# A change to a kernel

A Trainium2 kernel in raw Bass. Each change is traced through the code before it is run; then its result is given, and at the end why.

## The inputs

From the reference program:

~~~python
kernel_name = 'mk_gnn_resnorm_d2_gnn_r8_466ef2'
~~~

The reference program's inputs, by name, type and shape:

~~~text
x: float32 [6250, 512]
src: int32 [106250]
dst: int32 [106250]
L0_gnn_W_l: float32 [512, 512]
L0_gnn_b_l: float32 [512]
L0_gnn_W_r: float32 [512, 512]
L1_gnn_W_self: float32 [512, 512]
L1_gnn_b_self: float32 [512]
L1_gnn_W_neigh: float32 [512, 512]
L1_gnn_b_neigh: float32 [512]
L1_gnn_ln_gamma: float32 [512]
L1_gnn_ln_beta: float32 [512]
~~~

## The kernel

This version passes the check below. Parts that the changes do not touch are left out, as marked.

~~~python
import concourse.bass as bass
from concourse import mybir
from contextlib import ExitStack
P = 128
def gnn_two_layers(nc, x, src, dst, w_l_t, b_l, w_r_t, w_self_t, b_self, w_neigh_t, b_neigh, gamma, beta, out):
    f32, f16, bf16, i32 = mybir.dt.float32, mybir.dt.float16, mybir.dt.bfloat16, mybir.dt.int32
    ALU, ACT, AX = mybir.AluOpType, mybir.ActivationFunctionType, mybir.AxisListType
    ds = bass.ds
    N, D = x.shape
    E = src.shape[0]
    T = -(-N // P)
    LAST = N - (T - 1) * P
    KC = D // P
    U = 16
    H = U // 2
    EC = -(-(-(-E // P)) // U) * U
    EFULL, EREST = E // EC, E - E // EC * EC
    GROUP = (2, 1)
    GROUPS = [-(-(-(-E // (P * g)) + T - 1) * g // U) * U // g for g in GROUP]
    assert all((E + T * (P * g - 1)) // (P * g) <= n for n, g in zip(GROUPS, GROUP))
    CHUNKS = [n * g for n, g in zip(GROUPS, GROUP)]
    WIN = P * GROUP[0]
    NWIN = -(-E // WIN)
    WB = 4
    WP = NWIN // WB
    WREST = E - (NWIN - 1) * WIN
    assert WB * WP == NWIN and GROUPS[0] <= 512 and NWIN + T - 1 <= GROUPS[0]
    CW = max(CHUNKS)
    EPS = 1e-5
    GB = 8
    SB = 8
    PB = 4
    TW = 2 * D + 4
    XS = 14
    HS = 10
    assert D ** 0.5 * 2 ** HS < 65504
    BATCH = 7
    NOWHERE = 8191
# ... lines 39 to 41 left out
    with ctx:
        def sb(name, shape, dt):
            return ctx.enter_context(nc.sbuf_tensor(name, shape, dt))
        def sem(name):
            return ctx.enter_context(nc.semaphore(name))
# ... lines 47 to 55 left out
        flat = sb("flat", [P, 6 * EC], f32)
# ... lines 57 to 85 left out
        MB = PB
        RB = 3
        HC = EC // 2
        MARK = 2.0 ** 18
# ... lines 90 to 107 left out
        HB = 4
        PAIR = [0, 1, 2] * 5 + [1]
        assert len(PAIR) == U
        def pair_before(k):
            return next(d for d in range(1, U + 1) if PAIR[(k - d) % U] == PAIR[k])
        acc = sb("acc", [P, T, D + 1], f32)
        rdeg = sb("rdeg", [P, T], f32)
        has = sb("has", [P, T], f32)
# ... lines 116 to 121 left out
        PICK = 2 * KC * D // P
        vec = [where[:, :, :].bitcast(f32).rearrange("p a c -> p (a c)")[:, k * D:(k + 1) * D] for k in range(3)]
        vec += [edges[:, :, :].bitcast(f32).rearrange("p a c -> p (a c)")[:, k * D:(k + 1) * D] for k in range(2)]
        OB = 4
        plain = rows[:, :, :].rearrange("p b w -> p (b w)")
        own = plain[:, 0:2 * OB * D].bitcast(f32).rearrange("p (b d) -> p b d", b=OB)
# ... lines 128 to 130 left out
        mean_nb = flat[:, 0:2 * D].rearrange("p (b d) -> p b d", b=2)
        t_nb = flat[:, 2 * D:4 * D].rearrange("p (b d) -> p b d", b=2)
        t_own = flat[:, 4 * D:6 * D].rearrange("p (b d) -> p b d", b=2)
        r, y = flat[:, 6 * D:7 * D], flat[:, 7 * D:8 * D]
        hin, uout, h_t = (flat[:, k * D:(k + 1) * D] for k in (8, 7, 0))
        part_t = flat[:, 0:2 * D].rearrange("p (b d) -> p b d", b=2)
        rr = [flat[:, 2 * D:3 * D], spot[:, :, :].rearrange("p a c -> p (a c)").bitcast(f32)]
        yy = [flat[:, 3 * D:4 * D], flat[:, 4 * D:5 * D], apart[:, :, :].rearrange("p a c -> p (a c)").bitcast(f32),
              onehot[:, :, :].rearrange("p a c -> p (a c)").bitcast(f32)]
        hb = flat[:, 5 * D:7 * D].rearrange("p (b d) -> p b d", b=2)
        assert 9 * D <= 6 * EC
        u_in = [a[:, 0:D] if a.dtype == f32 else a[:, 0:D].bitcast(f32) for a in (g_loc[0], g_idx[0], g_loc[1], g_idx[1])]
        sum_a, nm_a, sq_a, sd_a, rs_a = (sb(f"{n}_a", [P, OB], f32) for n in ("sum", "nm", "sq", "sd", "rs"))
        sum_b, nm_b, sq_b, sd_b, rs_b, nb_b = (sb(f"{n}_b", [P, OB], f32) for n in ("sum", "nm", "sq", "sd", "rs", "nb"))
        st = sb("st", [P, 6], f32)
        mv = sb("mv", [P, 2], f32)
        sd = sb("sd", [P, 1], f32)
        rs = sb("rs", [P, 1], f32)
        ps = ctx.enter_context(nc.psum_tensor("ps", [P, 8, 512], f32))
        tables = [nc.dram_tensor(f"table{l}", [T * P, TW], f16, kind="Internal").ap() for l in range(2)]
        h_dram = nc.dram_tensor("h_scratch", [T * P, D], f32, kind="Internal").ap()
        u_dram = nc.dram_tensor("u_scratch", [T * P, D], f32, kind="Internal").ap()
        s_pad = sem("s_pad")
        s_edges = sem("s_edges")
        s_wins = sem("s_wins")
        s_vec = sem("s_vec")
        s_x = [sem(f"s_x{k}") for k in range(5)]
        s_iota = sem("s_iota")
        s_sel = sem("s_sel")
        s_const = sem("s_const")
        s_w = sem("s_w")
        v = sem("v")
# ... lines 163 to 188 left out
        s_deg = sem("s_deg")
        s_own = [sem(f"s_own{k}") for k in range(OB)]
# ... lines 191 to 198 left out
        s_res = sem("s_res")
        s_st = [sem(f"s_st{k}") for k in range(2)]
        s_lin = sem("s_lin")
        s_ltr = sem("s_ltr")
        s_ltc = sem("s_ltc")
        s_lproj = sem("s_lproj")
        s_lev = sem("s_lev")
        s_lst = sem("s_lst")
        s_uin = [sem(f"s_uin{k}") for k in range(OB)]
        s_ub = sem("s_ub")
        s_bb = sem("s_bb")
        s_hb = sem("s_hb")
        s_y = sem("s_y")
        s_sum = sem("s_sum")
        s_na = sem("s_na")
        s_nm = sem("s_nm")
        s_sqa = sem("s_sqa")
        s_sqb = sem("s_sqb")
        s_ra = sem("s_ra")
        s_rb = sem("s_rb")
        s_y1 = sem("s_y1")
        s_da = sem("s_da")
        s_db = sem("s_db")
        s_nb = sem("s_nb")
# ... lines 223 to 228 left out
        XG = 12
        def chunk0(layer):
            return layer * CHUNKS[0]
        def group0(layer):
            return layer * GROUPS[0]
        def slot_tiles(slots, k):
            return (T - 1 - k) // slots + 1
        def stored(layer, t, k):
            n = (t - k) // 2 + 1
            return 32 * n if layer == 0 else 32 * slot_tiles(2, k) + 16 * n
        def loaded(layer, t, k):
            return 16 * (layer * slot_tiles(OB, k) + (t - k) // OB + 1)
        def over_tiles(eng, body):
            for t in range(OB):
                body(t, t)
            with eng.Fori(1, T // OB - 1) as i:
                for k in range(OB):
                    body(OB * i + k, k)
            for t in range(T // OB * OB - OB, T):
                body(t, t % OB)
        def mod2(t, k):
            return k % 2
        FULL16 = EFULL // 16 * 16
        @block.sync
        def _(sp):
# ... lines 254 to 276 left out
            for layer in range(2):
# ... lines 278 to 280 left out
                else:
                    sp.wait_ge(lists[1]["placed"], EC)
                    for n, a in enumerate((b_l, b_self, b_neigh, gamma, beta)):
                        sp.dma_start(vec[n], a.rearrange("(o d) -> o d", o=1).to_broadcast([P, D])).then_inc(s_vec, 16)
                sp.dma_start(w_a[:], wa.rearrange("(k p) n -> p k n", p=P)).then_inc(s_w, 16)
                sp.dma_start(w_b[:], wb.rearrange("(k p) n -> p k n", p=P)).then_inc(s_w, 16)
                source = (x, h_dram)[layer]
                target = (h_dram, out)[layer]
                def load(t, k, n=P):
                    sp.dma_start(own[0:n, k, :], source[ds(t * P, n), :] if not isinstance(t, int)
                                 else source[t * P:t * P + n, :]).then_inc(s_own[k], 16)
                    if layer == 1:
                        sp.dma_start(u_in[k], u_dram[ds(t * P, P), :] if not isinstance(t, int)
                                     else u_dram[t * P:t * P + P, :]).then_inc(s_uin[k], 16)
                def tile(t, k):
                    rows_of = (lambda a: a[t * P:t * P + n, :]) if isinstance(t, int) else (lambda a: a[ds(t * P, n), :])
                    if layer == 0:
                        n = P
                        sp.wait_ge(s_res, t + 1)
                        sp.dma_start(rows_of(target), res[:, k % 2, :]).then_inc(s_st[k % 2], 16)
                        sp.dma_start(rows_of(tables[1]), res_tab[:, k % 2, :]).then_inc(s_st[k % 2], 16)
                    else:
                        n = LAST if isinstance(t, int) and t == T - 1 else P
                        if not isinstance(t, int) or t + OB < T:
                            sp.wait_ge(s_y, t + 1)
                            load(t + OB, k)
                        sp.wait_ge(s_out, t + 1)
                        sp.dma_start(rows_of(target), res[0:n, k % 2, :]).then_inc(s_st[k % 2], 16)
                        return
                    if not isinstance(t, int) or t + OB < T:
                        last = isinstance(t, int) and t + OB == T - 1
                        load(t + OB, k, LAST if last else P)
                if layer == 1:
                    for k in range(2):
                        sp.wait_ge(s_st[k], stored(0, T - 1 - (T - 1 - k) % 2, k))
                    def side(t):
                        sp.dma_start(hin, h_dram[t * P:t * P + P, :] if isinstance(t, int)
                                     else h_dram[ds(t * P, P), :]).then_inc(s_lin, 16)
                    def side_store(t):
                        sp.wait_ge(s_lev, t + 1)
                        sp.dma_start(u_dram[t * P:t * P + P, :] if isinstance(t, int)
                                     else u_dram[ds(t * P, P), :], uout).then_inc(s_lst, 16)
                    side(0)
                    with sp.Fori(1, T) as t:
                        sp.wait_ge(s_ltr, t)
                        side(t)
                        side_store(t - 1)
                    side_store(T - 1)
                    sp.wait_ge(s_lst, 16 * T)
                sp.wait_ge(s_mm, chunk0(layer) + CHUNKS[layer])
                for t in range(OB):
                    load(t, t)
                over_tiles(sp, tile)
            for k in range(2):
                sp.wait_ge(s_st[k], stored(1, T - 1 - (T - 1 - k) % 2, k))
        @block.gpsimd
        def _(pool):
            nc.gpsimd.iota(iota_node[:], pattern=[[1, P]], base=0, channel_multiplier=0,
                           allow_small_or_imprecise_dtypes=True).then_inc(s_iota, 1)
            nc.gpsimd.iota(iota_chunk[:], pattern=[[1, CW]], base=0, channel_multiplier=0,
                           allow_small_or_imprecise_dtypes=True).then_inc(s_iota, 1)
            nc.gpsimd.iota(iota_bin[:], pattern=[[1, T]], base=0, channel_multiplier=0,
                           allow_small_or_imprecise_dtypes=True).then_inc(s_iota, 1)
            nc.gpsimd.memset(tri[:], 1.0).then_inc(s_sel, 1)
            nc.gpsimd.memset(ident[:], 0.0).then_inc(s_sel, 1)
            nc.gpsimd.memset(ones[:], 1.0).then_inc(s_const, 1)
            nc.gpsimd.memset(zeros[:], 0.0)
            nc.gpsimd.memset(row_unit[:], 2.0 ** -HS)
            nc.gpsimd.memset(eps[:], EPS).then_inc(s_const, 1)
            pool.wait_ge(s_sel, 2)
            nc.gpsimd.affine_select(out=tri[:], in_=tri[:], compare_op=ALU.is_gt, fill=0.0, base=0,
                                    pattern=[[1, P]], channel_multiplier=-1).then_inc(s_const, 1)
            nc.gpsimd.affine_select(out=ident[:], in_=ident[:], compare_op=ALU.not_equal, fill=1.0, base=0,
                                    pattern=[[1, P]], channel_multiplier=-1).then_inc(s_const, 1)
            pool.wait_ge(s_scale, 1)
            with pool.Fori(0, T // BATCH) as i:
                for k in range(BATCH):
                    pool.wait_ge(s_high, BATCH * i + k + 1)
                    nc.gpsimd.tensor_copy(rows[:, k, 2 * D:2 * D + 2].bitcast(f32), scale[:, ds(BATCH * i + k, 1)])
                    nc.gpsimd.tensor_copy(rows[:, k, 2 * D + 2:2 * D + 4].bitcast(bf16)[:, 0:1],
# ... lines 361 to 363 left out
            for layer in range(2):
                if layer == 0:
                    for k in range(BATCH):
                        pool.wait_ge(s_tab[k], 16 * (T // BATCH))
                else:
                    def clear(t, k):
                        pool.wait_ge(s_mean, t + 1)
                        nc.gpsimd.tensor_copy(acc[:, ds(t, 1), :].rearrange("p o d -> p (o d)"),
                                              zeros[:]).then_inc(s_zero, 1)
                    over_tiles(pool, clear)
                    for k in range(2):
                        pool.wait_ge(s_st[k], stored(0, T - 1 - (T - 1 - k) % 2, k))
                def gathers(i, first=False):
                    for k in range(U):
                        if k % H == 0:
                            pool.wait_ge(s_idx, (layer * CHUNKS[0]) // H + 2 * i + k // H + 1)
                        if not (first and k < GB):
                            used = chunk0(layer) + U * i + k - GB + 1
                            if not isinstance(used, int):
                                used = pool.to_reg(used)
                            pool.wait_ge(s_sel, 2)
                            pool.wait_ge(s_mm, used)
                        nc.gpsimd.indirect_dma_start(
                            out=rows[:, k % GB, :], out_offset=None, in_=tables[layer][:, :],
                            in_offset=bass.IndirectOffsetOnAxis(ap=idx_ring[:, k:k + 1], axis=0),
                        ).then_inc(s_row[k % GB], 16)
                gathers(0, first=(layer == 0))
                with pool.Fori(1, CHUNKS[layer] // U) as i:
                    gathers(i)
            pool.wait_ge(s_deg, 2)
            def biases(t, k):
                if not (isinstance(t, int) and t == 0):
                    pool.wait_ge(s_ub, t)
                nc.gpsimd.tensor_scalar(hin, vec[2], has[:, ds(t, 1)], None, ALU.mult).then_inc(s_bb, 1)
                pool.wait_ge(s_bb, t + 1)
                pool.wait_ge(s_uin[k], 16 * ((t - k) // OB + 1))
                nc.gpsimd.tensor_tensor(u_in[k], u_in[k], hin, ALU.add).then_inc(s_ub, 1)
                pool.wait_ge(s_own[k], loaded(1, t, k))
                if not (isinstance(t, int) and t < 2):
                    pool.wait_ge(s_y, t - 1)
                nc.gpsimd.tensor_tensor(hb[:, k % 2, :], own[:, k, :], vec[4], ALU.add).then_inc(s_hb, 1)
            for t in range(T):
                biases(t, t % OB)
        @block.vector
        def _(dve):
            V = nc.vector
            steps = [0]
            chain = [v]
            def link(ins):
                steps[0] += 1
                ins.then_inc(chain[0], 1)
                dve.wait_ge(chain[0], steps[0])
            def loop(n, per, body, start=0):
                begun = steps[0]
                with dve.Fori(start, n) as i:
                    steps[0] = begun + (i - start) * per
                    body(i)
                steps[0] = begun + (n - start) * per
# ... lines 422 to 430 left out
            dve.wait_ge(s_const, 4)
            V.scalar_tensor_tensor(tri_mark[:], ident[:], MARK, tri[:], ALU.mult, ALU.add).then_inc(s_mark, 1)
            dve.wait_ge(s_edges, 16 * 9)
            link(V.tensor_tensor(pos[:, 0:EC], edges[:, 1, :], dst_next, ALU.is_gt))
            V.tensor_reduce(bad[:], pos[:, 0:EC], AX.X, ALU.add).then_inc(s_flag, 1)
            dve.wait_ge(s_wins, 16 * 2 * (2 * WB + 1))
            dve.wait_ge(s_iota, 3)
# ... lines 438 to 441 left out
            link(V.tensor_scalar(w_tf[:], w_ti[:], float(T - 1), None, ALU.min))
            V.scalar_tensor_tensor(w_n[:], w_tf[:, 1, :], 1.0, w_tf[:, 0, :], ALU.add, ALU.subtract).then_inc(s_wn, 1)
            dve.wait_ge(s_w0, 1)
            link(V.tensor_copy(w_0[:], ps[0:WP, 0, 0:WB]))
            link(V.tensor_tensor(w_1[:], w_0[:], w_n[:], ALU.add))
            link(V.tensor_tensor(w_d[:], w_tf[:, 0, :], w_0[:], ALU.subtract))
            for b in range(WB):
                V.tensor_scalar(win_t[:, b, :], ones[0:WP, :], w_d[:, b:b + 1], None, ALU.mult)
                link(V.tensor_scalar(w_hot[:, b, :], iota_chunk[0:WP, 0:GROUPS[0]], w_0[:, b:b + 1], None, ALU.is_ge))
                V.scalar_tensor_tensor(w_hot[:, b, :], iota_chunk[0:WP, 0:GROUPS[0]], w_1[:, b:b + 1],
                                       w_hot[:, b, :], ALU.is_lt, ALU.mult).then_inc(s_whot, 1)
            dve.wait_ge(s_flag, 2)
            V.tensor_scalar(unsorted[:], ps[0:1, 0, 64:65], 1.0, None, ALU.min).then_inc(s_flag, 1)
            group = "p (c g) -> p c g"
            def maxima(k0, k1):
                for k in range(k0, k1):
                    tiles = slice(k * XG, min((k + 1) * XG, T))
                    dve.wait_ge(s_x[k], 16)
                    link(V.tensor_reduce(top[:, tiles], acc[:, tiles, 0:D], AX.X, ALU.max, apply_absolute_value=True))
# ... lines 461 to 470 left out
            def make_mask(s, n, b):
                if n >= MB:
                    dve.wait_ge(s["used"], n - MB + 1)
                V.tensor_scalar(mask[n % MB], binf[:], iota_bin[:, b:b + 1], None, ALU.is_equal).then_inc(s["mask"], 1)
            def bin_starts(layer):
# ... lines 476 to 505 left out
                link(V.tensor_scalar(part_i, start_i, 127, None, ALU.bitwise_and))
                V.tensor_scalar(start_lo, part_i, 0.5, None, ALU.mult).then_inc(s["starts"], 1)
                dve.wait_ge(s["starts"], 1)
                link(V.memset(pos, MARK - 1.0))
            def positions(layer, beside=None):
                s = lists[layer]
                halves = "p (h c) -> p h c"
# ... lines 513 to 531 left out
            def unpack(layer):
                s, n = lists[layer], CHUNKS[layer]
                dve.wait_ge(s["placed"], EC)
                halves = "p (h c) -> p h c"
                v2i, v2h = (flat[:, k * 1024:k * 1024 + n].bitcast(i32) for k in (0, 1))
                link(V.tensor_copy(v2i.rearrange(halves, h=2), ps[:, 2:4, 0:n // 2]))
                link(V.tensor_scalar(v2h, v2i, 8, None, ALU.arith_shift_right))
                link(V.scalar_tensor_tensor(g_idx[layer][:].rearrange(halves, h=2), ps[:, 0:2, 0:n // 2], 8.0,
                                            v2h.rearrange(halves, h=2), ALU.mult, ALU.add))
                link(V.tensor_scalar(v2h, v2i, 255, None, ALU.bitwise_and))
                link(V.tensor_scalar(g_loc[layer][:], v2h, -1.0, None, ALU.add))
            dve.wait_ge(s_flag, 3)
            flag = dve.value_load(unsorted[0:1, 0:1], min_val=0, max_val=1)
            with dve.If(flag > 0):
                outer, steps[0], chain[0] = steps[0], 0, v_gen
                bin_starts(0)
                positions(0)
                def bin_column(c, k, first=False):
                    s = lists[0]
                    col = PB * c + k
                    if not first:
                        dve.wait_ge(s["placed"], col - PB + 1)
                    V.tensor_scalar(put1[:, k, :], iota_node[:], lo[:, ds(col, 1)], val1[:, ds(col, 1)],
                                    ALU.is_equal, ALU.mult)
                    V.tensor_scalar(put2[:, k, :], iota_node[:], lo[:, ds(col, 1)], val2[:, ds(col, 1)],
                                    ALU.is_equal, ALU.mult)
                    V.tensor_scalar(where[:, k, 0:CHUNKS[0]], iota_chunk[:, 0:CHUNKS[0]], hi[:, ds(col, 1)], None,
                                    ALU.is_equal).then_inc(s["where"], 1)
# ... lines 560 to 573 left out
            def low(t):
                k = t % BATCH
                dve.wait_ge(s_high, t + 1)
                V.scalar_tensor_tensor(rows[:, k, D:2 * D], acc[:, t, 0:D], inv[:, t:t + 1], rows[:, k, 0:D], ALU.mult,
                                       ALU.subtract).then_inc(s_low, 1)
            positions(1, beside=low)
            def hand_over(layer, i, half):
                V.tensor_scalar(loc_ring[:, half * H:half * H + H], g_loc[layer][:, ds(i * U + half * H, H)],
                                -1.0 if layer else 1.0, None, ALU.mult)
                V.tensor_copy(idx_ring[:, half * H:half * H + H],
                              g_idx[layer][:, ds(i * U + half * H, H)]).then_inc(s_idx, 1)
            def hot(layer, i, k, first):
                n = chunk0(layer) + U * i + k
                dve.wait_ge(s_row[k % GB], 16 * (chunk0(layer) // GB + (U // GB) * i + k // GB + 1))
                assert SB == GB
                V.tensor_scalar(onehot[:, k % SB, :], iota_node[:], loc_ring[:, k:k + 1],
                                rows[:, k % GB, 2 * D:2 * D + 2].bitcast(f32), ALU.is_equal, ALU.mult).then_inc(s_hot, 1)
            def add(layer, i, q, first=False):
                g = GROUP[layer]
                done = group0(layer) + U // g * i + q
                tile = dve.value_load(g_tile[layer][0:1, ds(U // g * i + q, 1)], min_val=0, max_val=T - 1)
                if not (first and q == 0):
                    dve.wait_ge(s_acc, done)
                dve.wait_ge(s_mm, chunk0(layer) + U * i + g * (q + 1))
                part = ps[:, 4 + 2 * (q % 2):6 + 2 * (q % 2), :].rearrange("p b c -> p (b c)")[:, 0:D + 1]
                tile_acc = acc[:, ds(tile, 1), :].rearrange("p o d -> p (o d)")
                V.tensor_tensor(tile_acc, tile_acc, part, ALU.add).then_inc(s_acc, 1)
            def spots(i, k, first):
                s, col = lists[1], U * i + k
# ... lines 603 to 613 left out
                                    iota_node[:].rearrange("p (o j) -> p o j", o=1).to_broadcast([P, PB, P]),
                                    lo_ring[:, k:k + PB].rearrange("p (b o) -> p b o", o=1).to_broadcast([P, PB, P]),
                                    ALU.is_equal).then_inc(s["spot"], PB)
                if not (first and k < PB):
                    dve.wait_ge(s["placed"], col - PB + 1)
                V.tensor_scalar(where[:, k % PB, 0:CHUNKS[1]], iota_chunk[:, 0:CHUNKS[1]], hi_ring[:, k:k + 1], None,
                                ALU.is_equal).then_inc(s["where"], 1)
            def evict(t):
                dve.wait_ge(s_lproj, t + 1)
                if not isinstance(t, int):
                    dve.wait_ge(s_lst, 16 * t)
                V.tensor_tensor(uout, ps[:, 1, :], vec[1], ALU.add).then_inc(s_lev, 1)
            def chunks(layer, i, first=False, last=False, place=False):
                g = GROUP[layer]
                for k in range(U):
                    if k % H == 0 and not (first and layer == 0 and k == 0):
                        dve.wait_ge(s_hot, chunk0(layer) + U * i + k)
                    if k == 0:
                        hand_over(layer, i, 1)
                        dve.wait_ge(s_idx, (layer * CHUNKS[0]) // H + 2 * i + 1)
                    if k == H and not last:
                        hand_over(layer, i + 1, 0)
                        dve.wait_ge(s_idx, (layer * CHUNKS[0]) // H + 2 * i + 2)
                    if place:
                        spots(i, k, first)
                    hot(layer, i, k, first and layer == 0)
                    if k % g == 0 and k // g >= 2:
                        add(layer, i, k // g - 2, first and layer == 0)
                    elif k % g == 0 and not first:
                        add(layer, i - 1, U // g - 2 + k // g)
                if last:
                    add(layer, i, U // g - 2)
                    add(layer, i, U // g - 1)
            def add_chunk(i, k):
                n = U * i + k
                tile = dve.value_load(g_tile[1][0:1, ds(n, 1)], min_val=0, max_val=T - 1)
                dve.wait_ge(s_acc, group0(1) + n)
                dve.wait_ge(s_mm, chunk0(1) + n + 1)
                part = ps[:, 2 + 2 * PAIR[k]:4 + 2 * PAIR[k], :].rearrange("p b c -> p (b c)")[:, 0:D + 1]
                tile_acc = acc[:, ds(tile, 1), :].rearrange("p o d -> p (o d)")
                V.tensor_tensor(tile_acc, tile_acc, part, ALU.add).then_inc(s_acc, 1)
            def adds(i, first=False, last=False, side=None):
                if not first:
                    dve.wait_ge(s_mm, chunk0(1) + U * i)
                hand_over(1, i, 1)
                if not first:
                    add_chunk(i - 1, U - 1)
                for k in range(U - 1):
                    if side is not None and k == U // 2 - 2:
                        evict(side)
                    if k == H - 1 and not last:
                        dve.wait_ge(s_mm, chunk0(1) + U * i + H)
                        hand_over(1, i + 1, 0)
                    add_chunk(i, k)
                if last:
                    add_chunk(i, U - 1)
            for layer in range(2):
                iters = CHUNKS[layer] // U
# ... lines 672 to 676 left out
                        chunks(0, i, place=True)
                    with dve.Fori(EC // U, iters - 1) as i:
                        chunks(0, i)
                    chunks(0, iters - 1, last=True)
                    unpack(1)
                else:
                    dve.wait_ge(s_hot, CHUNKS[0])
                    hand_over(1, 0, 0)
                    dve.wait_ge(s_zero, 7 + T)
                    adds(0, first=True)
                    adds(1, side=0)
                    with dve.Fori(2, T + 1) as i:
                        adds(i, side=i - 1)
                    with dve.Fori(T + 1, iters - 1) as i:
                        adds(i)
                    adds(iters - 1, last=True)
                dve.wait_ge(s_acc, group0(layer) + GROUPS[layer])
                link(V.tensor_scalar(rdeg[:], acc[:, :, D], 1.0, None, ALU.max))
                link(V.tensor_scalar(has[:], acc[:, :, D], 1.0, None, ALU.min))
                V.reciprocal(rdeg[:], rdeg[:]).then_inc(s_deg, 1)
                if layer == 0:
                    dve.wait_ge(s_vec, 16 * 5)
# ... lines 699 to 704 left out
                def tile(t, k):
                    steps[0] = begun + t * per
                    part, slot = ps[:, 4 + 2 * (k % 2), :], k % 2
                    dve.wait_ge(s_proj, t + 1)
                    link(V.scalar_tensor_tensor(r, vec[0], has[:, ds(t, 1)], part, ALU.mult, ALU.add))
                    link(V.tensor_tensor(r, r, own[:, k, :], ALU.add))
                    V.bn_stats(st[:], r).then_inc(v, 1)
                    steps[0] += 1
                    now = steps[0] if isinstance(steps[0], int) else dve.to_reg(steps[0])
                    dve.wait_ge(s_edges, 16 * 9)
                    dve.wait_ge(v, now)
                    V.bn_aggr(mv[:], st[:]).then_inc(s_var, 1)
                    dve.wait_ge(s_var, t + 1)
                    dve.wait_ge(s_sd, t + 1)
                    link(V.reciprocal(rs[:], sd[:]))
                    if not (isinstance(t, int) and t < 2):
                        dve.wait_ge(s_st[slot], stored(0, t - 2, slot))
                    link(V.tensor_scalar(res[:, slot, :], r, mv[:, 0:1], rs[:, 0:1], ALU.subtract, ALU.mult))
                    link(V.tensor_scalar(res_tab[:, slot, 0:D], res[:, slot, :], 2.0 ** HS, None, ALU.mult))
                    V.scalar_tensor_tensor(res_tab[:, slot, D:2 * D], res[:, slot, :], 2.0 ** HS,
                                           res_tab[:, slot, 0:D], ALU.mult, ALU.subtract).then_inc(s_res, 1)
                    if isinstance(t, int):
                        assert steps[0] == begun + (t + 1) * per, (steps[0], begun, t)
                over_tiles(dve, tile)
            def since(count, t, n):
                if not (isinstance(t, int) and t < n):
                    dve.wait_ge(count, t - n + 1)
            def relus(t, k):
                x1, col = rr[k % 2], slice(k, k + 1)
                dve.wait_ge(s_pp, t + 1)
                dve.wait_ge(s_ub, t + 1)
                since(s_sqa, t, 2)
                since(s_y1, t, 2)
                V.scalar_tensor_tensor(x1, ps[:, 4 + k, :], rdeg[:, ds(t, 1)], u_in[k], ALU.mult, ALU.add).then_inc(s_ev, 1)
                dve.wait_ge(s_ev, t + 1)
                dve.wait_ge(s_own[k], loaded(1, t, k))
                V.scalar_tensor_tensor(x1, x1, 0.0, own[:, k, :], ALU.max, ALU.add, accum_out=sum_a[:, col]).then_inc(s_sum, 1)
                dve.wait_ge(s_sum, t + 1)
                V.tensor_scalar(nm_a[:, col], sum_a[:, col], -1.0 / D, None, ALU.mult).then_inc(s_na, 1)
            def centre(t, k):
                col = slice(k, k + 1)
                dve.wait_ge(s_na, t + 1)
                since(s_out, t, OB)
                V.scalar_tensor_tensor(yy[k], rr[k % 2], nm_a[:, col], vec[3], ALU.add, ALU.mult).then_inc(s_y1, 1)
                dve.wait_ge(s_da, t + 1)
                V.reciprocal(rs_a[:, col], sd_a[:, col]).then_inc(s_ra, 1)
            def outer_sums(t, k):
                col = slice(k, k + 1)
                dve.wait_ge(s_y1, t + 1)
                dve.wait_ge(s_ra, t + 1)
                dve.wait_ge(s_hb, t + 1)
                V.scalar_tensor_tensor(yy[k], yy[k], rs_a[:, col], hb[:, k % 2, :], ALU.mult, ALU.add,
                                       accum_out=sum_b[:, col]).then_inc(s_y, 1)
                dve.wait_ge(s_y, t + 1)
                V.tensor_scalar(nm_b[:, col], sum_b[:, col], -1.0 / D, None, ALU.mult).then_inc(s_nm, 1)
            def factors(t, k):
                col = slice(k, k + 1)
                dve.wait_ge(s_db, t + 1)
                V.reciprocal(rs_b[:, col], sd_b[:, col]).then_inc(s_rb, 1)
                dve.wait_ge(s_rb, t + 1)
                V.tensor_tensor(nb_b[:, col], nm_b[:, col], rs_b[:, col], ALU.mult).then_inc(s_nb, 1)
            def norms(t, k):
                relus(t, k)
                if not (isinstance(t, int) and t < 2):
                    factors(t - 2, (k + 2) % OB)
                if not (isinstance(t, int) and t < 1):
                    outer_sums(t - 1, (k + 3) % OB)
                centre(t, k)
            over_tiles(dve, norms)
            factors(T - 2, (T - 2) % OB)
            outer_sums(T - 1, (T - 1) % OB)
            factors(T - 1, (T - 1) % OB)
        @block.tensor
        def _(pe):
            def mm(*args, **kw):
                return nc.tensor.matmul(*args, skip_group_check=True, **kw)
            pe.wait_ge(s_const, 4)
            pe.wait_ge(s_flag, 1)
            mm(ps[:, 0, 64:65], ones[:], bad[:], start=True, stop=True).then_inc(s_flag, 1)
            pe.wait_ge(s_wn, 1)
            for b in range(WB):
# ... lines 786 to 795 left out
            def prepare(layer):
# ... lines 797 to 805 left out
                pe.wait_ge(s["cs"], 1)
                mm(ps[0:T, 6, 0:1], tri[0:T, 0:T], nch[:], start=True, stop=True).then_inc(s["cscol"], 1)
                pe.wait_ge(s["past"], 1)
                half = GROUPS[layer] // 2
# ... lines 810 to 828 left out
                pe.wait_ge(s["list"], 1)
            def place(layer, col, k, start=False, stop=False):
                s, half = lists[layer], CHUNKS[layer] // 2
                pe.wait_ge(s["where"], col + 1)
                if layer:
                    pe.wait_ge(s["put"], col + 1)
                for n, put in enumerate((put1, put2)):
                    for b in range(2):
                        last = mm(ps[:, 2 * n + b, 0:half], put[:, k % PB, :],
                                  where[:, k % PB, b * half:(b + 1) * half], start=start, stop=stop)
                last.then_inc(s["placed"], 1)
# ... lines 840 to 851 left out
            def side_turn(t):
                pe.wait_ge(s_lin, 16 * (t + 1))
                if not isinstance(t, int):
                    pe.wait_ge(s_ltc, t)
                for j in range(KC):
                    last = nc.tensor.transpose(ps[:, 0, j * P:(j + 1) * P], hin[:, j * P:(j + 1) * P], ident[:])
                last.then_inc(s_ltr, 1)
            def side_product(t, j):
                if j == 0:
                    pe.wait_ge(s_ltc, t + 1)
                    if not isinstance(t, int):
                        pe.wait_ge(s_lev, t)
                last = mm(ps[:, 1, :], h_t[:, j * P:(j + 1) * P], w_b[:, j, :], start=(j == 0), stop=(j == KC - 1))
                if j == KC - 1:
                    last.then_inc(s_lproj, 1)
            def sums(layer, i, first=False, placing=None):
                g = GROUP[layer]
                for k in range(U):
# ... lines 870 to 882 left out
                    mm(ps[:, bank + 1, 0:1], lhs, row[:, 2 * D + 2:2 * D + 4].bitcast(bf16)[:, 0:1],
                       start=start, stop=stop).then_inc(s_mm, 1)
            def row_sums(i, first=False, side=None):
                for k in range(U):
                    n = U * i + k
# ... lines 888 to 896 left out
                    mm(ps[:, bank + 1, 0:1], lhs, row[:, 2 * D + 2:2 * D + 4].bitcast(bf16)[:, 0:1],
                       start=True, stop=True).then_inc(s_mm, 1)
                    if side is not None and k == 1:
                        side_turn(side)
                    if side is not None and k >= U // 2 and k % 2 == 0:
                        side_product(side, (k - U // 2) // 2)
            for layer in range(2):
# ... lines 904 to 923 left out
                def turn(t, k):
                    g = layer * T + t
                    pe.wait_ge(s_mean, g + 1)
                    if not (isinstance(g, int) and g == 0):
                        pe.wait_ge(s_tc, g)
                    for j in range(KC):
                        nc.tensor.transpose(ps[:, 0, j * P:(j + 1) * P], mean_nb[:, k % 2, j * P:(j + 1) * P], ident[:])
                    pe.wait_ge(s_own[k % OB], loaded(layer, t, k % OB))
                    for j in range(KC):
                        last = nc.tensor.transpose(ps[:, 1, j * P:(j + 1) * P], own[:, k % OB, j * P:(j + 1) * P], ident[:])
                    last.then_inc(s_tr, 1)
                def tile(t, k):
                    g = layer * T + t
                    if not (isinstance(t, int) and t == T - 1):
                        turn(t + 1, k + 1)
                    pe.wait_ge(s_tc, g + 1)
                    if not (isinstance(g, int) and g < 2):
                        pe.wait_ge(s_res, g - 1)
                    for n, (lhs, w) in enumerate(((t_nb, w_a), (t_own, w_b))):
                        for j in range(KC):
                            last = mm(ps[:, 4 + 2 * (k % 2), :], lhs[:, k % 2, j * P:(j + 1) * P], w[:, j, :],
                                      start=(n == 0 and j == 0), stop=(n == 1 and j == KC - 1))
                    last.then_inc(s_proj, 1)
                turn(0, 0)
                over_tiles(pe, tile)
            def turn_sum(t, k):
                if not (isinstance(t, int) and t < 2):
                    pe.wait_ge(s_ptc, t - 1)
                for j in range(KC):
                    last = nc.tensor.transpose(ps[:, k % 2, j * P:(j + 1) * P],
                                               acc[:, t, j * P:(j + 1) * P], ident[:])
                last.then_inc(s_pt, 1)
            def project(t, k):
                if not (isinstance(t, int) and t == T - 1):
                    turn_sum(t + 1, k + 1)
                pe.wait_ge(s_ptc, t + 1)
                if not (isinstance(t, int) and t < OB):
                    pe.wait_ge(s_ev, t - OB + 1)
                for j in range(KC):
                    last = mm(ps[:, 4 + k, :], part_t[:, k % 2, j * P:(j + 1) * P], w_a[:, j, :],
                              start=(j == 0), stop=(j == KC - 1))
                last.then_inc(s_pp, 1)
# ... lines 966 to 987 left out
            def high(i, first=False):
                for k in range(BATCH):
                    if not first:
                        act.wait_ge(s_tab[k], 16 * i)
                    nc.scalar.activation(rows[:, k, 0:D], acc[:, ds(BATCH * i + k, 1), 0:D].rearrange("p o d -> p (o d)"),
                                         ACT.Copy, scale=inv[:, ds(BATCH * i + k, 1)]).then_inc(s_high, 1)
            def clear(i):
                act.wait_ge(s_low, BATCH * i + BATCH)
                nc.scalar.activation(acc[:, BATCH * i:BATCH * i + BATCH, :] if isinstance(i, int) else acc[:, ds(BATCH * i, BATCH), :],
                                     zeros[:, 0:1].rearrange("p (a b) -> p a b", a=1).to_broadcast([P, BATCH, D + 1]),
                                     ACT.Copy).then_inc(s_zero, 1)
# ... lines 999 to 1003 left out
            def puts(c, first=False):
                s = lists[1]
                for k in range(2 * PB):
                    col = 2 * PB * c + k
                    if k % PB == 0:
                        act.wait_ge(s["spot"], col + PB)
                    if not (first and k < PB):
                        act.wait_ge(s["placed"], col - PB + 1)
                    nc.scalar.activation(put1[:, k % PB, :], spot[:, k, :], ACT.Copy, scale=val1[:, ds(col, 1)])
                    nc.scalar.activation(put2[:, k % PB, :], spot[:, k, :], ACT.Copy,
                                         scale=val2[:, ds(col, 1)]).then_inc(s["put"], 1)
# ... lines 1015 to 1018 left out
            def mean(t, k):
                if not (isinstance(t, int) and t < 2):
                    act.wait_ge(s_tr, t - 1)
                nc.scalar.activation(mean_nb[:, k % 2, :], acc[:, ds(t, 1), 0:D].rearrange("p o d -> p (o d)"),
                                     ACT.Copy, scale=rdeg[:, ds(t, 1)]).then_inc(s_mean, 1)
            def turned(t, k):
                act.wait_ge(s_tr, t + 1)
                if not (isinstance(t, int) and t < 2):
                    act.wait_ge(s_proj, t - 1)
                nc.scalar.activation(t_nb[:, k % 2, :], ps[:, 0, :], ACT.Copy)
                nc.scalar.activation(t_own[:, k % 2, :], ps[:, 1, :], ACT.Copy).then_inc(s_tc, 1)
            def tile(t, k):
                if not (isinstance(t, int) and t + 2 >= T):
                    mean(t + 2, k)
                if not (isinstance(t, int) and t + 1 >= T):
                    turned(t + 1, k + 1)
                act.wait_ge(s_var, t + 1)
                nc.scalar.activation(sd[:], mv[:, 1:2], ACT.Sqrt, bias=eps[:]).then_inc(s_sd, 1)
# ... lines 1037 to 1040 left out
            def side_turned(t):
                act.wait_ge(s_ltr, t + 1)
                if not isinstance(t, int):
                    act.wait_ge(s_lproj, t)
                nc.scalar.activation(h_t, ps[:, 0, :], ACT.Copy).then_inc(s_ltc, 1)
# ... lines 1046 to 1068 left out
            def sum_turned(t, k):
                act.wait_ge(s_pt, t + 1)
                if not (isinstance(t, int) and t < 2):
                    act.wait_ge(s_pp, t - 1)
                nc.scalar.activation(part_t[:, k % 2, :], ps[:, k % 2, :], ACT.Copy).then_inc(s_ptc, 1)
            junk = [ps[:, 2, :], ps[:, 3, :]]
            def spread_a(t, k):
                col = slice(k, k + 1)
                act.wait_ge(s_na, t + 1)
                nc.scalar.activation(junk[0], rr[k % 2], ACT.Square, bias=nm_a[:, col],
                                     accum_out=sq_a[:, col]).then_inc(s_sqa, 1)
                act.wait_ge(s_sqa, t + 1)
                nc.scalar.activation(sd_a[:, col], sq_a[:, col], ACT.Sqrt, bias=eps[:], scale=1.0 / D).then_inc(s_da, 1)
            def spread_b(t, k):
                col = slice(k, k + 1)
                act.wait_ge(s_nm, t + 1)
                nc.scalar.activation(junk[1], yy[k], ACT.Square, bias=nm_b[:, col],
                                     accum_out=sq_b[:, col]).then_inc(s_sqb, 1)
                act.wait_ge(s_sqb, t + 1)
                nc.scalar.activation(sd_b[:, col], sq_b[:, col], ACT.Sqrt, bias=eps[:], scale=1.0 / D).then_inc(s_db, 1)
            def result(t, k):
                slot, col = k % 2, slice(k, k + 1)
                act.wait_ge(s_nb, t + 1)
                act.wait_ge(s_st[slot], stored(1, t - 2, slot) if not (isinstance(t, int) and t < 2)
                            else stored(0, T - 1 - (T - 1 - slot) % 2, slot))
                nc.scalar.activation(res[:, slot, :], yy[k], ACT.Identity, scale=rs_b[:, col],
                                     bias=nb_b[:, col]).then_inc(s_out, 1)
            def finish(t, k):
                spread_a(t, k)
                if not (isinstance(t, int) and t < 2):
                    result(t - 2, (k + 2) % OB)
                if not (isinstance(t, int) and t < 1):
                    spread_b(t - 1, (k + 3) % OB)
                if not (isinstance(t, int) and t + 2 >= T):
                    sum_turned(t + 2, k + 2)
# ... lines 1104 to 1109 left out
def kernel(x, src, dst, L0_gnn_W_l, L0_gnn_b_l, L0_gnn_W_r, L1_gnn_W_self, L1_gnn_b_self, L1_gnn_W_neigh,
# ... lines 1111 to 1120 left out
    for name, a in given:
        a = np.ascontiguousarray(a)
        arrays[f"in_{name}"] = a
        args.append(nc.dram_tensor(f"in_{name}", a.shape, mybir.dt.from_np(a.dtype), kind="ExternalInput").ap())
    out = nc.dram_tensor("out_0", arrays["in_x"].shape, mybir.dt.float32, kind="ExternalOutput").ap()
# ... lines 1126 to 1129 left out
~~~

## The check

Each version is built for the chip and then run in the instruction-level simulator with its race detector on. The run must end, and the outputs must be finite and agree with the reference within bounds. A version can fail by a data race, a semaphore race, a deadlock, NaN or inf, wrong values, a read of memory that it has not written, or a refusal by the build. The simulator fills memory that was never written with NaN and refuses most reads of bytes that still belong to an earlier tile.

## Change 1, to the kernel above

~~~diff
--- before.py
+++ after.py
@@ -137,7 +137,8 @@
         rr = [flat[:, 2 * D:3 * D], spot[:, :, :].rearrange("p a c -> p (a c)").bitcast(f32)]
         yy = [flat[:, 3 * D:4 * D], flat[:, 4 * D:5 * D], apart[:, :, :].rearrange("p a c -> p (a c)").bitcast(f32),
               onehot[:, :, :].rearrange("p a c -> p (a c)").bitcast(f32)]
-        hb = flat[:, 5 * D:7 * D].rearrange("p (b d) -> p b d", b=2)
+        hb = flat[:, 5 * D:9 * D].rearrange("p (b d) -> p b d", b=OB)
+        hbout = flat[:, 2 * D:3 * D]
         assert 9 * D <= 6 * EC
         u_in = [a[:, 0:D] if a.dtype == f32 else a[:, 0:D].bitcast(f32) for a in (g_loc[0], g_idx[0], g_loc[1], g_idx[1])]
         sum_a, nm_a, sq_a, sd_a, rs_a = (sb(f"{n}_a", [P, OB], f32) for n in ("sum", "nm", "sq", "sd", "rs"))
@@ -150,6 +151,7 @@
         tables = [nc.dram_tensor(f"table{l}", [T * P, TW], f16, kind="Internal").ap() for l in range(2)]
         h_dram = nc.dram_tensor("h_scratch", [T * P, D], f32, kind="Internal").ap()
         u_dram = nc.dram_tensor("u_scratch", [T * P, D], f32, kind="Internal").ap()
+        hb_dram = nc.dram_tensor("hb_scratch", [T * P, D], f32, kind="Internal").ap()
         s_pad = sem("s_pad")
         s_edges = sem("s_edges")
         s_wins = sem("s_wins")
@@ -205,9 +207,10 @@
         s_lev = sem("s_lev")
         s_lst = sem("s_lst")
         s_uin = [sem(f"s_uin{k}") for k in range(OB)]
+        s_hbin = [sem(f"s_hbin{k}") for k in range(OB)]
+        s_lhb = sem("s_lhb")
+        s_hst = sem("s_hst")
         s_ub = sem("s_ub")
-        s_bb = sem("s_bb")
-        s_hb = sem("s_hb")
         s_y = sem("s_y")
         s_sum = sem("s_sum")
         s_na = sem("s_na")
@@ -292,6 +295,8 @@
                     if layer == 1:
                         sp.dma_start(u_in[k], u_dram[ds(t * P, P), :] if not isinstance(t, int)
                                      else u_dram[t * P:t * P + P, :]).then_inc(s_uin[k], 16)
+                        sp.dma_start(hb[:, k, :], hb_dram[ds(t * P, P), :] if not isinstance(t, int)
+                                     else hb_dram[t * P:t * P + P, :]).then_inc(s_hbin[k], 16)
                 def tile(t, k):
                     rows_of = (lambda a: a[t * P:t * P + n, :]) if isinstance(t, int) else (lambda a: a[ds(t * P, n), :])
                     if layer == 0:
@@ -320,13 +325,20 @@
                         sp.wait_ge(s_lev, t + 1)
                         sp.dma_start(u_dram[t * P:t * P + P, :] if isinstance(t, int)
                                      else u_dram[ds(t * P, P), :], uout).then_inc(s_lst, 16)
+                    def beta_store(t):
+                        sp.wait_ge(s_lhb, t + 1)
+                        sp.dma_start(hb_dram[t * P:t * P + P, :] if isinstance(t, int)
+                                     else hb_dram[ds(t * P, P), :], hbout).then_inc(s_hst, 16)
                     side(0)
                     with sp.Fori(1, T) as t:
+                        beta_store(t - 1)
                         sp.wait_ge(s_ltr, t)
                         side(t)
                         side_store(t - 1)
+                    beta_store(T - 1)
                     side_store(T - 1)
                     sp.wait_ge(s_lst, 16 * T)
+                    sp.wait_ge(s_hst, 16 * T)
                 sp.wait_ge(s_mm, chunk0(layer) + CHUNKS[layer])
                 for t in range(OB):
                     load(t, t)
@@ -390,20 +402,6 @@
                 gathers(0, first=(layer == 0))
                 with pool.Fori(1, CHUNKS[layer] // U) as i:
                     gathers(i)
-            pool.wait_ge(s_deg, 2)
-            def biases(t, k):
-                if not (isinstance(t, int) and t == 0):
-                    pool.wait_ge(s_ub, t)
-                nc.gpsimd.tensor_scalar(hin, vec[2], has[:, ds(t, 1)], None, ALU.mult).then_inc(s_bb, 1)
-                pool.wait_ge(s_bb, t + 1)
-                pool.wait_ge(s_uin[k], 16 * ((t - k) // OB + 1))
-                nc.gpsimd.tensor_tensor(u_in[k], u_in[k], hin, ALU.add).then_inc(s_ub, 1)
-                pool.wait_ge(s_own[k], loaded(1, t, k))
-                if not (isinstance(t, int) and t < 2):
-                    pool.wait_ge(s_y, t - 1)
-                nc.gpsimd.tensor_tensor(hb[:, k % 2, :], own[:, k, :], vec[4], ALU.add).then_inc(s_hb, 1)
-            for t in range(T):
-                biases(t, t % OB)
         @block.vector
         def _(dve):
             V = nc.vector
@@ -620,9 +618,14 @@
                                 ALU.is_equal).then_inc(s["where"], 1)
             def evict(t):
                 dve.wait_ge(s_lproj, t + 1)
-                if not isinstance(t, int):
+                if not (isinstance(t, int) and t == 0):
                     dve.wait_ge(s_lst, 16 * t)
                 V.tensor_tensor(uout, ps[:, 1, :], vec[1], ALU.add).then_inc(s_lev, 1)
+            def add_beta(t):
+                dve.wait_ge(s_lin, 16 * (t + 1))
+                if not (isinstance(t, int) and t == 0):
+                    dve.wait_ge(s_hst, 16 * t)
+                V.tensor_tensor(hbout, hin, vec[4], ALU.add).then_inc(s_lhb, 1)
             def chunks(layer, i, first=False, last=False, place=False):
                 g = GROUP[layer]
                 for k in range(U):
@@ -652,13 +655,15 @@
                 part = ps[:, 2 + 2 * PAIR[k]:4 + 2 * PAIR[k], :].rearrange("p b c -> p (b c)")[:, 0:D + 1]
                 tile_acc = acc[:, ds(tile, 1), :].rearrange("p o d -> p (o d)")
                 V.tensor_tensor(tile_acc, tile_acc, part, ALU.add).then_inc(s_acc, 1)
-            def adds(i, first=False, last=False, side=None):
+            def adds(i, first=False, last=False, side=None, beside=None):
                 if not first:
                     dve.wait_ge(s_mm, chunk0(1) + U * i)
                 hand_over(1, i, 1)
                 if not first:
                     add_chunk(i - 1, U - 1)
                 for k in range(U - 1):
+                    if beside is not None and k == 2:
+                        add_beta(beside)
                     if side is not None and k == U // 2 - 2:
                         evict(side)
                     if k == H - 1 and not last:
@@ -683,10 +688,11 @@
                     dve.wait_ge(s_hot, CHUNKS[0])
                     hand_over(1, 0, 0)
                     dve.wait_ge(s_zero, 7 + T)
-                    adds(0, first=True)
-                    adds(1, side=0)
-                    with dve.Fori(2, T + 1) as i:
-                        adds(i, side=i - 1)
+                    adds(0, first=True, beside=0)
+                    adds(1, side=0, beside=1)
+                    with dve.Fori(2, T) as i:
+                        adds(i, side=i - 1, beside=i)
+                    adds(T, side=T - 1)
                     with dve.Fori(T + 1, iters - 1) as i:
                         adds(i)
                     adds(iters - 1, last=True)
@@ -732,11 +738,13 @@
             def relus(t, k):
                 x1, col = rr[k % 2], slice(k, k + 1)
                 dve.wait_ge(s_pp, t + 1)
-                dve.wait_ge(s_ub, t + 1)
+                dve.wait_ge(s_uin[k], loaded(0, t, k))
                 since(s_sqa, t, 2)
                 since(s_y1, t, 2)
                 V.scalar_tensor_tensor(x1, ps[:, 4 + k, :], rdeg[:, ds(t, 1)], u_in[k], ALU.mult, ALU.add).then_inc(s_ev, 1)
                 dve.wait_ge(s_ev, t + 1)
+                V.scalar_tensor_tensor(x1, vec[2], has[:, ds(t, 1)], x1, ALU.mult, ALU.add).then_inc(s_ub, 1)
+                dve.wait_ge(s_ub, t + 1)
                 dve.wait_ge(s_own[k], loaded(1, t, k))
                 V.scalar_tensor_tensor(x1, x1, 0.0, own[:, k, :], ALU.max, ALU.add, accum_out=sum_a[:, col]).then_inc(s_sum, 1)
                 dve.wait_ge(s_sum, t + 1)
@@ -752,8 +760,8 @@
                 col = slice(k, k + 1)
                 dve.wait_ge(s_y1, t + 1)
                 dve.wait_ge(s_ra, t + 1)
-                dve.wait_ge(s_hb, t + 1)
-                V.scalar_tensor_tensor(yy[k], yy[k], rs_a[:, col], hb[:, k % 2, :], ALU.mult, ALU.add,
+                dve.wait_ge(s_hbin[k], loaded(0, t, k))
+                V.scalar_tensor_tensor(yy[k], yy[k], rs_a[:, col], hb[:, k, :], ALU.mult, ALU.add,
                                        accum_out=sum_b[:, col]).then_inc(s_y, 1)
                 dve.wait_ge(s_y, t + 1)
                 V.tensor_scalar(nm_b[:, col], sum_b[:, col], -1.0 / D, None, ALU.mult).then_inc(s_nm, 1)
@@ -762,7 +770,7 @@
                 dve.wait_ge(s_db, t + 1)
                 V.reciprocal(rs_b[:, col], sd_b[:, col]).then_inc(s_rb, 1)
                 dve.wait_ge(s_rb, t + 1)
-                V.tensor_tensor(nb_b[:, col], nm_b[:, col], rs_b[:, col], ALU.mult).then_inc(s_nb, 1)
+                V.tensor_scalar(nb_b[:, col], nm_b[:, col], rs_b[:, col], None, ALU.mult).then_inc(s_nb, 1)
             def norms(t, k):
                 relus(t, k)
                 if not (isinstance(t, int) and t < 2):
@@ -770,6 +778,7 @@
                 if not (isinstance(t, int) and t < 1):
                     outer_sums(t - 1, (k + 3) % OB)
                 centre(t, k)
+            dve.wait_ge(s_deg, 2)
             over_tiles(dve, norms)
             factors(T - 2, (T - 2) % OB)
             outer_sums(T - 1, (T - 1) % OB)
~~~

### Trace

1. Hunks in order.
- `hb` grows from `flat[5D:7D]` to `flat[5D:9D]`, four slots. New `hbout` is `flat[2D:3D]`.
- New DRAM tensor `hb_dram`.
- New `s_hbin[0..3]`, `s_lhb`, `s_hst`. `s_bb` and `s_hb` go.
- SP `load` also fills `hb[:, k, :]` in layer 1.
- SP gains `beta_store`, and a wait on `s_hst` of 16T.
- Pool's `biases` is removed.
- DVE `evict` changes its guard; `add_beta` is new.
- `adds` takes `beside`; the trips are regrouped 0, 1, 2..T-1, T.
- `relus` waits on `s_uin` and adds `vec[2]*has` itself.
- `outer_sums` reads `hb[:, k, :]`.
- `nb_b` becomes a `tensor_scalar`.
- `dve.wait_ge(s_deg, 2)` precedes the norms.

2. Layout. Bank-wide reads such as `ps[:, 1, :]` beside D-wide operands put D at 512. `hb` covers columns 2560 to 4607: slot 2 is `uout` (7D:8D), slot 3 is `hin` (8D:9D). The kept `assert 9 * D <= 6 * EC` bounds it. `hbout` is 1024 to 1535, which is also half of `t_nb`, `v2h` and later `rr[0]`. These aliases need ordering.

3. Can `hbout` be written while layer 0 still uses `t_nb`? PE reads `t_nb` in the projections and raises `s_proj`; DVE waited `s_proj` to T in its layer 0 `tile`. ACT's writes of `t_nb` precede `s_tc`, which PE waited on. `unpack(1)` used `v2h` on DVE with a `link` after each use. All of that is behind DVE at `adds(0)`. Closed.

4. `hin` now has two readers, PE's transposes and `add_beta`. Trip t of SP: `beta_store(t - 1)` waits `s_lhb` >= t, then `sp.wait_ge(s_ltr, t)`, then `side(t)`. For t=1 both readers of tile 0 have finished before the overwrite. `add_beta(t)` waits `s_lin` >= 16(t+1). Only one such load is in flight, because `s_ltr` >= t itself follows PE's wait for 16t, so no later load can fill the count.

5. `hbout` reuse: `add_beta(t)` waits `s_hst` >= 16t, so the store of t-1 has read its bytes. `beta_store(t)` waits `s_lhb` >= t+1, whose instruction came after that wait, so stores do not overlap on the semaphore. `evict(0)` skips `s_lst`, and `evict(T-1)`, now called with a Python integer, waits 16(T-1) because the guard excludes only t == 0. The old guard would have skipped it; the new one does not.

6. Does SP now deadlock with DVE and PE? First trips: DVE in `adds(0)` at k=2 waits `s_lin` 16; `side(0)` needs only layer 0's stores, which are done. It raises `s_lhb` to 1; SP stores beta 0, waits `s_ltr` 1 and issues `side(1)`, then sits in `side_store(0)` for `s_lev` 1. DVE reaches `adds(1)` k=2, needing `s_lin` 32 and `s_hst` 16: both were issued before SP blocked. At k=6 it evicts 0 and frees SP.
Middle, t=40: `add_beta(40)` at k=2 needs `side(40)`, which SP reaches after `side_store(38)`, freed by `evict(38)` in `adds(39)` k=6, already executed. It also needs `s_ltr` 40 from `side_turn(39)`.
Last: `add_beta(T-1)` runs in the Fori trip T-1; `adds(T, side=T-1)` evicts. After its loop SP runs `beta_store(T - 1)` then `side_store(T - 1)`. Counts reach T on both.

7. PE's side: `side_turn(t)` sits at k==1 of `row_sums`. The loop that picks its trips is left out, but the `evict` placement is unchanged, with tile i-1 in `adds(i)`. The new requirement before `side(t)` is only `s_lhb` >= t. If tile t rides in trip t, `add_beta(t-1)` at k=2 of `adds(t-1)` needs earlier chunks that PE has already multiplied. The new edge is met earlier in DVE order than the existing `evict` edge, so no cycle appears in the printed lines.

8. The four-slot `hb` load overwrites `hin` and `uout`. Before it SP waits `s_lst` 16T (stores have read `uout`) and `s_hst` 16T. PE's final read of `hin` is behind `s_ltr`, `s_ltc`, `s_lproj`, `s_lev`, `s_lst` in chain; DVE's is behind `s_lhb`. Columns 5D:7D were `t_own` and `r`, finished before the layer 0 stores that SP waited on. Closed.

9. `hb_dram` rows: each of T stores writes P rows, and `h_scratch` also received full P rows from layer 0. So the padded tail is written before `load` reads full P rows. All stores are confirmed by `s_hst` 16T.

10. Reload of slots: `load(t + OB, k)` waits `s_y` >= t+1. `outer_sums(t)` reads `hb` in the very instruction that raises `s_y`. Earlier reads in `relus(t)` of `u_in` and `own` were waited by `s_ev` and `s_sum`. `loaded(0, t, k)` is 16((t-k)//OB+1): 16 for tiles 0..3, 32 for 4..7. `s_uin` and `s_hbin` count only layer 1, so layer 0 of that formula is right. `s_own` keeps `loaded(1, ...)`, right as well.

11. The removed Pool block carried waits on `s_deg`, `s_uin`, `s_own`, `s_y`. `rdeg` and `has` are now protected by `dve.wait_ge(s_deg, 2)`; `has` was also linked. `u_in` is protected by `s_uin`; `own` still by `s_own`. No printed line still names `s_bb` or `s_hb`, and `s_ub` now has one producer and one waiter on DVE.

12. `relus`: first ps*rdeg + u_in into `x1`, wait `s_ev`, then vec[2]*has + x1, wait `s_ub`, then relu plus own. The Trainium skill (VectorE) warns that its drain does not make a same-engine read-after-write safe; each link here has a semaphore. The sum equals the old u + bias form. `rr[0]` overlies `hbout`, but `s_uin` follows SP's `s_hst` wait.

13. Is the beta term equal? Formerly `own + vec[4]`, with `own` from `h_dram`; now `hin + vec[4]`, also from `h_dram`, f32. `vec[4]` was waited for with `s_vec` 80 in layer 0, on DVE. `vec` regions are not written later in the printed lines.

14. `nb_b` as `tensor_scalar`: `rs_b[:, col]` is an f32 [P, 1] pointer, which the Trainium skill allows on VectorE. `nm_b` is ordered by `s_nm` through ACT's `s_db`; `rs_b` by `s_rb`. The new DVE inputs all start at partition 0. Semaphores grow by four net; the total cannot be formed here.

15. Weighing: no printed line leaves an access open. The riskiest is the `hb` DMA over `hin` and `uout`, closed by `sp.wait_ge(s_lst, 16 * T)` and `sp.wait_ge(s_hst, 16 * T)`. Next is the longer SP chain, which resolves in trips 0, 40 and T. Small doubt remains over the unseen `row_sums` calls. The forecast is a pass.

Verdict before the run: it passes the check (chance of passing: 85 in 100).

### Result

The version passed the check. It also gave the right result on a Trainium2 chip.

## Why change 1 passed

A near version failed with a data race:

~~~text
RaceCondition: Single-core race (core 0)
WRITE(flat) without proper synchronization with prior op READ(flat) that updates s_lst to 768, but this WRITE only waited on s_lst >= 752. The prior op is SDMA packets on HWDGE queue of SP (qSPDynamicHW) engines 0,1,2,3,4,5,6,7,8,9,10,11,12,13,14,15 (#372 on engine 0).
[cut]
~~~

From that version to this one:

~~~diff
--- before.py
+++ after.py
@@ -619,5 +619,5 @@
             def evict(t):
                 dve.wait_ge(s_lproj, t + 1)
-                if not isinstance(t, int):
+                if not (isinstance(t, int) and t == 0):
                     dve.wait_ge(s_lst, 16 * t)
                 V.tensor_tensor(uout, ps[:, 1, :], vec[1], ALU.add).then_inc(s_lev, 1)
@@ -779,4 +779,5 @@
                     outer_sums(t - 1, (k + 3) % OB)
                 centre(t, k)
+            dve.wait_ge(s_deg, 2)
             over_tiles(dve, norms)
             factors(T - 2, (T - 2) % OB)
~~~

The place most easily broken is `evict` on the last tile. Every `evict(t)` overwrites the single `uout` slice of `flat`, which the `side_store` of tile t-1 may still be reading. On the last tile only `dve.wait_ge(s_lst, 16 * t)` holds it back.

In the passing kernel the last tile came from `dve.Fori(2, T + 1)` as a loop value, so `if not isinstance(t, int):` let the wait through. Change 1 peels that trip into `adds(T, side=T - 1)`, a plain Python integer. The near version kept the old guard and so dropped the wait there.

Its message fits. The prior op is an SP-queue DMA read of `flat` raising `s_lst` to 768 = 16·48, the store of tile 47. The WRITE had waited only for 752 = 16·47, the wait of `evict(47)`. The write is therefore likely `evict(48)`, with T = 49; the message names neither.

The version here has `if not (isinstance(t, int) and t == 0):`, so tile 48 waits for 768. The rule comes from the code and the message: a buffer that a DMA reads may be rewritten after that DMA's completion count, and on the last tile nothing else orders the write. The DMA skill page likewise makes the full semaphore count the proof of completion.

The trace in hindsight. Step 5 decided it: it saw that `evict(T-1)` is now called with an integer, that the new guard makes it wait 16(T-1), and that the old guard would have skipped it. The near version's message shows exactly that skip, with 768 against 752. Step 7 rested on the left-out calls of `row_sums`; the pass settles the doubt about a cycle there for this simulator run, and the chip run gave the right result. Step 15 named the `hb` load over `hin` and `uout` as the riskiest access; both waits it quotes stand in the code, and the result agrees.

To carry over. When a loop trip is peeled into a call with a Python integer, recheck every guard in the body that tests `isinstance(t, int)`. A guard meant to skip a wait for the first trip may now skip it for the last one too.
